# A change to a kernel

A Trainium2 kernel in raw Bass. Each change is traced through the code before it is run; then its result is given, and at the end why.

## The inputs

From the reference program:

~~~python
kernel_name = 'mk_gnn_resnorm_d4_gnn_r8_66ef4c'
~~~

The reference program's inputs, by name, type and shape:

~~~text
x: float32 [6250, 128]
src: int32 [100000]
dst: int32 [100000]
edge_type_32: int32 [100000]
edge_weight: float32 [100000]
L0_gnn_W_lin: float32 [128, 128]
L0_gnn_b_lin: float32 [128]
L0_gnn_W_att: float32 [256, 4]
L0_gnn_b_att: float32 [4]
L1_gnn_W1: float32 [128, 128]
L1_gnn_b1: float32 [128]
L1_gnn_W2: float32 [128, 128]
L1_gnn_b2: float32 [128]
L2_gnn_W_r: float32 [32, 128, 128]
L2_gnn_Wq_w: float32 [128, 128]
L2_gnn_Wq_b: float32 [128]
L2_gnn_Wk_w: float32 [384, 128]
L2_gnn_Wk_b: float32 [128]
L2_gnn_rule_emb: float32 [100, 128]
L2_gnn_bias: float32 [128]
L2_gnn_ln_gamma: float32 [128]
L2_gnn_ln_beta: float32 [128]
L2_gnn_rule_ids: int32 [4]
L3_gnn_W: float32 [128, 128]
L3_gnn_a_src: float32 [128]
L3_gnn_a_dst: float32 [128]
L3_gnn_bias: float32 [128]
~~~

## The kernel

This version passes the check below. Parts that the changes do not touch are left out, as marked.

~~~python
from contextlib import ExitStack
import concourse.bass as bass
from concourse import mybir
P = 128
D = 128
N_NODES = 6250
N_EDGES = 100000
HEADS = 4
TYPES = 32
RULES = 4
NB = 50
NP = P * NB
# ... lines 13 to 18 left out
KRING = 6
# ... lines 20 to 39 left out
class Space:
    def __init__(self, nc, name):
        self.nc, self.name, self.ctx, self.sems = nc, name, ExitStack(), []
# ... lines 43 to 50 left out
    def sb(self, name, shape, dt=F32):
        return self.ctx.enter_context(self.nc.sbuf_tensor(f"{self.name}_{name}", shape, dt))
    def ps(self, name, shape, dt=F32):
        return self.ctx.enter_context(self.nc.psum_tensor(f"{self.name}_{name}", shape, dt))
    def sem(self, name):
        self.sems.append(self.nc.alloc_semaphore(f"{self.name}_{name}"))
        return self.sems[-1]
# ... lines 58 to 61 left out
    return nc.Fori(0, count, engines=(e,), head_slot={e: 0})
def hold(eng, sem, value):
    eng.wait_ge(sem, value)
    eng.nop(nofuse=True)
class Chain:
    def __init__(self, eng, sem):
        self.eng, self.sem, self.n, self.step, self.per, self.k = eng, sem, 0, None, 0, 0
# ... lines 69 to 89 left out
def bc_mid(ap, n):
    return ap.unsqueeze(1).to_broadcast([ap.shape[0], n, ap.shape[1]])
def bc_last(ap, n):
    return ap.unsqueeze(2).to_broadcast([ap.shape[0], ap.shape[1], n])
# ... lines 94 to 126 left out
    def __init__(self, nc, s, g, keys, pay=None):
# ... lines 128 to 143 left out
        for at, (kind, arg, negated) in enumerate(self.steps):
# ... lines 145 to 189 left out
        for at, (kind, _, _) in enumerate(self.steps):
# ... lines 191 to 217 left out
        for at, (kind, _, _) in enumerate(self.steps):
# ... lines 219 to 237 left out
    def __init__(self, nc, s, g, name, raw, turns):
        self.nc, self.g, self.raw, self.turns = nc, g, raw, turns
        self.hi, self.lo = s.sb(name + "hib", [P, NC], BF16), s.sb(name + "lob", [P, NC], BF16)
        self.oh, self.ol = s.sb(name + "oh", [P, RING2, P, TALLY], BF16), s.sb(name + "ol", [P, RING2, NB, TALLY], BF16)
        self.table = s.ps(name + "tally", [P, NB])
        self.offered, self.tallied, self.counted = s.sem(name + "offered"), s.sem(name + "tallied"), s.sem(name + "counted")
        self.batches = NC // TALLY
# ... lines 245 to 279 left out
def sort_by_source(nc, g, a, wide, keys, rows, sjn, raw, count_src, count_dst, src_s, at_dst):
    W8 = D + 2 * HEADS
    groups = [list(range(b, min(b + 3, NB))) for b in range(0, NB, 3)]
    with Space(nc, "sa") as s:
# ... lines 284 to 291 left out
        xT = s.sb("xT", [P, 2, 3, P])
# ... lines 293 to 297 left out
        hi, lo = s.sb("hi", [P, NC]), s.sb("lo", [P, NC])
        tallies = [Tally(nc, s, g, name, raw[:, k], net.turns) for k, name in enumerate(("s", "t"))]
        ready, io, vs, filled = s.sem("ready"), s.sem("io"), s.sem("vs"), s.sem("filled")
        edges, plain, nodes, weights, other, padded = (s.sem(n) for n in ("edges", "plain", "nodes", "weights", "other", "padded"))
# ... lines 302 to 306 left out
        with s.block() as block:
# ... lines 308 to 357 left out
            def _(pe):
# ... lines 359 to 385 left out
                def count(t_):
# ... lines 387 to 467 left out
def sort_by_target(nc, g, a, wide, keys, pay, counts, starts, at_dst, sjn, sj, got, rows, orders, sent):
    with Space(nc, "sd") as s:
        tmp = s.sb("tmp", [P, WIDE], I32)
        back = s.sb("back", [P, NC], I32)
        part = s.sb("part", [P, NC], I32)
        nothing, rowed = s.sb("nothing", [1, W3]), s.sem("rowed")
# ... lines 474 to 476 left out
        hi, lo = s.sb("hi", [P, NC]), s.sb("lo", [P, NC])
# ... lines 478 to 481 left out
        numbered, placed = s.sem("numbered"), s.sem("placed")
        with s.block() as block:
# ... lines 484 to 529 left out
            def _(sp):
# ... lines 531 to 546 left out
                sp.dma_start(g.weight[:], g.sorted_w.rearrange("(p j) -> p j", j=NC)).then_inc(fetched, 16)
# ... lines 548 to 550 left out
class Order:
    def __init__(self, s, name, by_strand=False):
        self.keep = s.sb(name + "keep", [P, NC])
        self.full = s.sb(name + "full", [P, P])
# ... lines 555 to 561 left out
WIDTH, RING, ACCS = 16, 6, 2
BATCHES = [(lo, lo + WIDTH) for lo in range(0, NC - WIDTH, WIDTH)] + [(NC - WIDTH, NC - WIDTH // 2), (NC - WIDTH // 2, NC)]
class Aside:
    def indices(self, v, chain, g, idx):
        return v.tensor_copy(idx[:], g.src[:, 0:NC])
    def psum(self, s):
        pass
    def on_vector(self, eng, chain, k):
        pass
    def on_scalar(self, act, k):
# ... lines 572 to 580 stand in the diff
        wide = weigh.wide
        acc = s.sb("acc", [P, ACCS, WIDTH, wide])
        idx = s.sb("idx", [P, NC], I32)
        aside.psum(s)
        ys, us, es, weighed, summed = s.sem("ys"), s.sem("us"), s.sem("es"), s.sem("weighed"), s.sem("summed")
        indexed = s.sem("indexed")
# ... lines 587 to 594 stand in the diff
            return acc[:, (k - 1) % ACCS, BATCHES[k - 1][1] - BATCHES[k - 1][0] - 1] if k else acc[:, ACCS - 1, WIDTH - 1]
        with s.block() as block:
            @block.vector
            def _(eng):
                v = nc.vector
                chain = Chain(eng, ys)
# ... lines 601 to 610 stand in the diff
                        eng.wait_ge(summed, lo)
                    w.weigh(eng, chain, k, lo, hi, sum_before(k, 0))
                    for u in range(hi - lo):
                        if lo + u:
                            eng.wait_ge(summed, lo + u)
                        v.scalar_tensor_tensor(acc[:, c, u, 0:D], sum_before(k, u)[:, 0:D], w.factor(k, lo, u), msg[:, u],
                                               ALU.mult, ALU.add).then_inc(summed, 1)
                eng.wait_ge(summed, NC)
                v.tensor_copy(g.tail[:, 0], sum_before(len(BATCHES), 0)[:, 0:D])
# ... lines 620 to 631 stand in the diff
                for k, (lo, hi) in enumerate(BATCHES):
# ... lines 633 to 639 stand in the diff
            def _(sp):
                out = prefix[0:EP].rearrange("(p j) f -> p (j f)", j=NC)
                for k, (lo, hi) in enumerate(BATCHES):
                    sp.wait_ge(summed, hi)
                    sp.dma_start(out[:, lo * wide:hi * wide], acc[:, k % ACCS, 0:hi - lo].rearrange("p u f -> p (u f)")).then_inc(stored[k % ACCS], 16)
                for r in range(ACCS):
                    sp.wait_ge(stored[r], 16 * len(range(r, len(BATCHES), ACCS)))
class Online3:
    wide = D + 2
    def __init__(self, sd, ends):
        self.sd, self.ends = sd, ends
# ... lines 651 to 654 left out
        self.rows, self.msg, self.v, self.order, self.weighed = rows, msg, nc.vector, order, weighed
# ... lines 656 to 661 left out
    def start(self, chain):
        v = self.v
        chain.add(v.memset(self.most[:, 0:1], -BIG))
        chain(v.tensor_scalar(self.gap[:], self.order.keep[:], BIG, -BIG, ALU.mult, ALU.add))
    def factor(self, k, lo, u):
        return self.x[:, k % 2, 0, u:u + 1]
    def weigh(self, eng, chain, k, lo, hi, before):
        n, h = hi - lo, k % 2
        v, e, old, d, x = self.v, self.e[:, 0:n], self.old[:, 0:n], self.d[:, h, :, 0:n], self.x[:, h, :, 0:n]
        rows, out, gap, most = self.rows[:, k % RING, 0:n], self.acc[:, k % ACCS, 0:n], self.gap[:, lo:hi], self.most[:, 1 + lo:1 + hi]
# ... lines 672 to 679 left out
        v.tensor_tensor(self.msg[:, 0:n], rows[:, :, 0:D], bc_last(x[:, 1], D), ALU.mult).then_inc(self.weighed, 1)
        chain.add(v.tensor_tensor_scan(out[:, :, D + 1], x[:, 0], x[:, 1], before[:, D + 1:D + 2], ALU.mult, ALU.add))
        eng.wait_ge(self.weighed, k + 1)
    def on_scalar(self, eng, k, n):
        eng.wait_ge(self.us, k + 1)
        self.nc.scalar.activation(self.x[:, k % 2, :, 0:n], self.d[:, k % 2, :, 0:n], ACT.Exp).then_inc(self.es, 1)
STRANDS = 4
STRIDE = NC // STRANDS
ABREAST = WIDTH // STRANDS
TURNS = [(lo, lo + ABREAST) for lo in range(0, STRIDE - ABREAST, ABREAST)] + [(STRIDE - ABREAST, STRIDE - ABREAST // 2), (STRIDE - ABREAST // 2, STRIDE)]
def strands(ap, lo, hi):
    return ap.rearrange("p (c j) -> p c j", c=STRANDS)[:, :, lo:hi]
def by_step(ap):
# ... lines 693 to 699 stand in the diff
        acc = s.sb("acc", [P, ACCS, WIDTH, D])
        keep, kept = s.ps("keep", [P, STRIDE, STRANDS]), s.ps("kept", [P, STRANDS, D])
        idx = s.sb("idx", [P, NC], I32)
        aside.psum(s)
        ys, us, es, weighed, summed = s.sem("ys"), s.sem("us"), s.sem("es"), s.sem("weighed"), s.sem("summed")
        indexed = s.sem("indexed")
# ... lines 706 to 711 stand in the diff
        with s.block() as block:
            @block.vector
            def _(eng):
                v = nc.vector
                chain = Chain(eng, ys)
                aside.indices(v, chain, g, idx).then_inc(indexed, 1)
# ... lines 718 to 726 stand in the diff
                        eng.wait_ge(summed, lo)
                    w.weigh(eng, chain, k, lo, hi)
                    for u in range(hi - lo):
                        if lo + u:
                            eng.wait_ge(summed, lo + u)
                        here = sums(k)[:, :, u]
                        chain(v.tensor_tensor(kept[:], last, bc_last(keep[:, lo + u], D), ALU.mult))
                        v.tensor_tensor(here, kept[:], by_strand(msg[:, 0:STRANDS * (hi - lo)])[:, :, u], ALU.add).then_inc(summed, 1)
                        last = here
                eng.wait_ge(summed, STRIDE)
# ... lines 737 to 748 stand in the diff
                for k, (lo, hi) in enumerate(TURNS):
                    aside.on_pool(pool, k)
                    if k >= RING:
                        hold(pool, weighed, k - RING + 1)
# ... lines 753 to 758 stand in the diff
            def _(sp):
                out = prefix[0:EP].rearrange("(p c j) f -> p c (j f)", c=STRANDS, j=STRIDE)
                for k, (lo, hi) in enumerate(TURNS):
                    for u in range(hi - lo):
                        sp.wait_ge(summed, lo + u + 1)
                        sp.dma_start(out[:, :, (lo + u) * D:(lo + u + 1) * D], sums(k)[:, :, u]).then_inc(stored[k % ACCS], 16)
                for r in range(ACCS):
                    sp.wait_ge(stored[r], 16 * sum(b - a for a, b in TURNS[r::ACCS]))
class Weighed:
    def on_scalar(self, act, k, n):
        pass
    def __init__(self, weight):
        self.weight = weight
    def __call__(self, nc, s, us, es, weighed, rows, msg):
        self.rows, self.msg, self.v, self.weighed = rows, msg, nc.vector, weighed
        self.factors = s.ps("factors", [P, STRIDE, STRANDS])
        return self
    def weigh(self, eng, chain, k, lo, hi):
# ... lines 777 to 779 left out
        rows, msg = by_strand(self.rows[:, k % RING, 0:n, 0:D]), by_strand(self.msg[:, 0:n])
        factor, half = self.factors[:, lo:hi].rearrange("p j c -> p c j"), STRANDS // 2
        chain.add(self.v.tensor_tensor(msg[:, 0:half], rows[:, 0:half], bc_last3(factor[:, 0:half], D), ALU.mult))
        self.v.tensor_tensor(msg[:, half:], rows[:, half:], bc_last3(factor[:, half:], D), ALU.mult).then_inc(self.weighed, 1)
        chain.until()
        eng.wait_ge(self.weighed, k + 1)
class Attended0(Weighed):
    def __init__(self, sj):
        self.sj = sj
# ... lines 789 to 793 left out
        self.rows, self.msg, self.v, self.weighed = rows, msg, nc.vector, weighed
        return self
    def weigh(self, eng, chain, k, lo, hi):
        n = STRANDS * (hi - lo)
        v, a, b, rows, half = self.v, self.a[:, k % 2, 0:n], self.b[:, k % 2, 0:n], self.rows[:, k % RING, 0:n], n // 2
# ... lines 799 to 805 left out
        def weigh(c):
# ... lines 807 to 812 left out
    def on_scalar(self, eng, k, n):
        eng.wait_ge(self.us, k + 1)
        self.nc.scalar.activation(self.b[:, k % 2, 0:n], self.a[:, k % 2, 0:n], ACT.Exp).then_inc(self.es, 1)
class StrandEnds:
    def __init__(self, nc, s, g, order):
        self.nc, self.g, self.order = nc, g, order
        self.run, self.lead, self.own = s.sb("srun", [P, NC]), s.sb("slead", [P, STRANDS]), s.sb("sown", [P, STRANDS])
        self.full, self.ps = s.sb("sfull", [P, STRANDS]), s.ps("sps", [P, P, STRANDS])
        self.gone, self.spread = s.sem("sgone"), s.sem("sspread")
    def on_vector(self, eng, chain):
        v, g, keep, run, lead, own = self.nc.vector, self.g, self.order.keep[:], self.run, self.lead, self.own
# ... lines 824 to 838 left out
    def on_tensor(self, pe):
        pe.wait_ge(self.gone, 1)
        for c in range(STRANDS):
            mm = self.nc.tensor.matmul(self.ps[:, :, c], self.full[:, c:c + 1].to_broadcast([P, P]), self.g.ident[:], start=True, stop=True)
        mm.then_inc(self.spread, 1)
def load_weights(nc, name, pairs):
    with Space(nc, name) as s:
        ld = s.sem("ld")
# ... lines 847 to 860 left out
GROUP = 4
# ... lines 862 to 864 left out
W3 = D + 2
def span(group):
    return slice(group[0], group[-1] + 1)
class Completion:
    def __init__(self, nc, s, g, order, prefix, width, ps):
        self.nc, self.g, self.order, self.prefix = nc, g, order, prefix
        self.ps, self.row, self.shifted = ps, s.sb("leadrow", [P, width]), s.sb("shifted", [P, P])
        self.turned, self.moved, self.back = s.sem("cturned"), s.sem("cmoved"), s.sem("cback")
        self.lead, self.fixed, self.sent, self.cleared = s.sem("clead"), s.sem("cfixed"), s.sem("csent"), s.sem("ccleared")
# ... lines 874 to 881 left out
    def on_tensor(self, pe):
        self.nc.tensor.transpose(self.ps[:, 0], self.g.tail[:, 0], self.g.ident[:]).then_inc(self.turned, 1)
        pe.wait_ge(self.moved, 1)
        self.nc.tensor.transpose(self.ps[:, 1], self.shifted[:], self.g.ident[:]).then_inc(self.back, 1)
    def on_vector(self, eng):
        v = self.nc.vector
        v.memset(self.shifted[:, 0:1], 0.0).then_inc(self.cleared, 1)
        eng.wait_ge(self.cleared, 1)
        eng.wait_ge(self.turned, 1)
        v.tensor_tensor_scan(self.shifted[:, 1:P], self.order.full[:, 0:P - 1], self.ps[:, 0, 0:P - 1], 0.0, ALU.mult, ALU.add).then_inc(self.moved, 1)
        eng.wait_ge(self.lead, 16)
        eng.wait_ge(self.back, 1)
        v.scalar_tensor_tensor(self.row[:], self.ps[:, 1], self.order.keep[:, 0:1], self.row[:], ALU.mult, ALU.add).then_inc(self.fixed, 1)
class StrandCompletion:
    def __init__(self, nc, s, g, order, prefix, ps, back):
        self.nc, self.g, self.order, self.prefix = nc, g, order, prefix
        self.ps, self.back, self.row, self.shifted = ps, back, s.sb("leadrow", [P, STRANDS, D]), s.sb("shifted", [P, P, STRANDS])
        self.turned, self.moved, self.returned = s.sem("cturned"), s.sem("cmoved"), s.sem("cback")
        self.lead, self.fixed, self.sent, self.cleared = s.sem("clead"), s.sem("cfixed"), s.sem("csent"), s.sem("ccleared")
# ... lines 901 to 910 left out
    def on_tensor(self, pe):
        t = self.nc.tensor
        ps = self.ps.rearrange("p u q -> p (u q)").rearrange("p (q c) -> p q c", c=STRANDS)
# ... lines 914 to 920 left out
    def on_vector(self, eng):
        v, n = self.nc.vector, P * STRANDS
        shifted, ps = self.shifted[:].rearrange("p q c -> p (q c)"), self.ps.rearrange("p u q -> p (u q)")
# ... lines 924 to 932 left out
class Norm:
    def __init__(self, nc, s, g, name):
        self.nc, self.g = nc, g
        self.m, self.r = s.sb(name + "m", [P, NB]), s.sb(name + "r", [P, NB])
        self.sq = s.sb(name + "sq", [P, GROUP, D])
        self.asked, self.squared, self.rooted = s.sem(name + "asked"), s.sem(name + "squared"), s.sem(name + "rooted")
# ... lines 939 to 953 left out
    def on_scalar(self, act, k, y):
        self.square(act, k, y)
        self.root(act, k, k)
    def apply(self, eng, chain, k, out, y, done, root=None):
# ... lines 958 to 967 left out
class Residual0(Aside):
    def __init__(self, nc, s, g, rows, some):
        self.nc, self.g, self.xl, self.some = nc, g, rows[:, :, 0:D], some
        self.none, self.part = s.sb("none", [P, NB]), s.sb("xlpart", [P, GROUP, D])
    def on_vector(self, eng, chain, k):
        v = self.nc.vector
        k -= 20
        if k == -1:
            chain(v.tensor_scalar(self.none[:], self.some[:], -1.0, 1.0, ALU.mult, ALU.add))
        if 0 <= k < len(GROUPS):
            b, n = span(GROUPS[k]), len(GROUPS[k])
            chain(v.tensor_tensor(self.part[:, 0:n], self.xl[:, b], bc_last(self.none[:, b], D), ALU.mult))
            chain(v.tensor_tensor(self.g.x[:, b], self.g.x[:, b], self.part[:, 0:n], ALU.add))
def tail0(nc, g, O):
    with Space(nc, "l0y") as s:
# ... lines 983 to 986 left out
        got = [s.sem(f"got{k}") for k in range(len(GROUPS))]
        with s.block() as block:
# ... lines 989 to 996 left out
            def _(eng):
# ... lines 998 to 1000 left out
                for i in range(len(GROUPS) + 1):
                    if i < len(GROUPS):
                        b = span(GROUPS[i])
                        eng.wait_ge(got[i], 16 * len(GROUPS[i]))
# ... lines 1005 to 1014 left out
            def _(sp):
                for group in GROUPS:
                    sp.wait_ge(normed, group[-1] + 1)
                    sp.dma_start(by_nodes(g.table1)[:, span(group)], g.x[:, span(group)]).then_inc(stored, 16)
                sp.wait_ge(stored, 16 * len(GROUPS))
class Tables2(Aside):
    def __init__(self, nc, s, g, a, wr):
        self.nc, self.g, self.a, self.wr = nc, g, a, wr
        self.wall, self.ball = s.sb("wall", [P, WALL]), s.sb("ball", [P, QROW])
        self.w1, self.w2, self.b1, self.b2 = s.sb("w1", [P, D]), s.sb("w2", [P, D]), s.sb("b1", [P, 1]), s.sb("b2", [P, D])
        self.wk2, self.wk3, self.kb, self.bqc = s.sb("wk2", [P, D]), s.sb("wk3", [P, D]), s.sb("kb", [P, 1]), s.sb("bqc", [P, 1])
        self.ids, self.rows = s.sb("ids", [RULES, 1], I32), s.sb("rows", [RULES, D])
        self.hr, self.rT, self.wqT = s.sb("hr", [P, TYPES]), s.sb("rT", [P, RULES]), s.sb("wqT", [P, D])
        self.krv = s.sb("krv", [P, TYPES + RULES])
        self.loads = 16 * 13
# ... lines 1030 to 1037 stand in the diff
            return
        loads = [(self.ids[:], a["L2_gnn_rule_ids"].rearrange("(k o) -> k o", o=1)),
                 (self.wall[:, 0:D], a["L2_gnn_Wq_w"]), (self.wall[:, QROW:WALL], a["L2_gnn_Wk_w"][0:D, :]),
                 (self.wk2[:], a["L2_gnn_Wk_w"][D:2 * D, :]), (self.wk3[:], a["L2_gnn_Wk_w"][2 * D:3 * D, :]),
                 (self.kb[:], a["L2_gnn_Wk_b"].rearrange("(k o) -> k o", o=1)), (self.bqc[:], a["L2_gnn_Wq_b"].rearrange("(k o) -> k o", o=1)),
# ... lines 1043 to 1045 left out
        for dst, src in loads:
            act.dma_start(dst, src).then_inc(self.ld, 16)
    def on_pool(self, pool, k):
        if k == 20:
            pool.wait_ge(self.ld, self.loads)
            self.nc.gpsimd.indirect_dma_start(out=self.rows[:], out_offset=None, in_=self.a["L2_gnn_rule_emb"],
                                              in_offset=bass.IndirectOffsetOnAxis(ap=self.ids[:, 0:1], axis=0)).then_inc(self.got, 16)
    def on_vector(self, eng, chain, k):
        v = self.nc.vector
        if k == 24:
            eng.wait_ge(self.ld, self.loads)
            chain(v.tensor_reduce(self.hr[:], self.wr[:], AX, ALU.add))
            v.tensor_scalar(self.hr[:], self.hr[:], 1.0 / D, None, ALU.mult).then_inc(self.avg, 1)
        if k == 28:
            eng.wait_ge(self.m1, 1)
            v.tensor_copy(self.rT[:], self.p1[:, 0, 0:RULES]).then_inc(self.a1, 1)
            v.tensor_copy(self.wqT[:], self.p1[:, 1]).then_inc(self.a1, 1)
        if k == 32:
            eng.wait_ge(self.m2, 1)
            v.tensor_scalar(self.krv[:, 0:TYPES], self.p2[:, 0:TYPES], self.kb[:, 0:1], None, ALU.add).then_inc(self.a2, 1)
            v.tensor_copy(self.krv[:, TYPES:TYPES + RULES], self.p2[:, TYPES:TYPES + RULES]).then_inc(self.a2, 1)
        if k == 36:
# ... lines 1068 to 1086 stand in the diff
        agg, qn = s.sb("agg", [P, NB, D]), s.sb("qn", [P, NB, QROW])
        kn = agg
        tp = [s.ps(f"tp{h}", [P, GROUP, P]) for h in range(2)]
        ph, py = s.ps("ph", [P, GROUP, P]), s.ps("py", [P, GROUP, P])
        qk = [s.ps(f"qk{u}", [P, WALL]) for u in range(GROUP)]
# ... lines 1092 to 1097 left out
        got = [s.sem(f"got{k}") for k in range(n)]
        with s.block() as block:
# ... lines 1100 to 1109 left out
            def _(pe):
                t = nc.tensor
                def score(j, us):
                    for u in us:
                        if u < len(GROUPS[j]):
# ... lines 1115 to 1118 left out
                            t.matmul(qk[u][:], xT[:, b, :], tab.wall[:], start=True, stop=True).then_inc(scored, 1)
# ... lines 1120 to 1231 left out
class Tables3(Aside):
    def __init__(self, nc, s, g, a):
        self.nc, self.g, self.a = nc, g, a
        self.w, self.wT, self.att = s.sb("w", [P, W3]), s.sb("wT", [P, D]), s.sb("att", [P, 2])
        self.bias2, self.gamma, self.beta, self.bias3 = (s.sb(n, [P, D]) for n in ("bias2", "gamma", "beta", "bias3"))
        self.ld, self.m1, self.a1, self.m2 = (s.sem(n) for n in ("ld", "m1", "a1", "m2"))
        self.loads = 16 * 7
    def psum(self, s):
        self.p = s.ps("p", [P, 2, P])
    def on_scalar(self, act, k):
        a = self.a
        if k:
            return
        loads = [(self.w[:, 0:D], a["L3_gnn_W"]), (self.att[:, 0:1], a["L3_gnn_a_src"].rearrange("(k o) -> k o", o=1)),
                 (self.att[:, 1:2], a["L3_gnn_a_dst"].rearrange("(k o) -> k o", o=1)), (self.bias2[:], row_bc(a["L2_gnn_bias"])),
                 (self.gamma[:], row_bc(a["L2_gnn_ln_gamma"])), (self.beta[:], row_bc(a["L2_gnn_ln_beta"])), (self.bias3[:], row_bc(a["L3_gnn_bias"]))]
        for dst, src in loads:
            act.dma_start(dst, src).then_inc(self.ld, 16)
    def on_vector(self, eng, chain, k):
        v = self.nc.vector
        if k == 24:
            eng.wait_ge(self.ld, self.loads)
            eng.wait_ge(self.m1, 1)
            v.tensor_copy(self.wT[:], self.p[:, 0]).then_inc(self.a1, 1)
# ... lines 1256 to 1262 stand in the diff
        pe.wait_ge(self.a1, 1)
        t.matmul(self.p[:, 1, 0:2], self.wT[:], self.att[:], start=True, stop=True).then_inc(self.m2, 1)
def tail2(nc, g, O, tab, hn, sd):
    n = len(GROUPS)
    with Space(nc, "l2y") as s:
        agg, z = s.sb("agg", [P, NB, D]), s.sb("z", [P, 3, GROUP, D])
        wide, init, first = s.sb("wide", [P, NC, 2]), s.sb("init", [P, W3]), s.sb("first", [P, 1], I32)
        xT = s.sb("xT", [P, 2, GROUP, P])
# ... lines 1271 to 1275 left out
        got = [s.sem(f"got{k}") for k in range(n)]
        with s.block() as block:
            @block.gpsimd
            def _(pool):
                done.on_pool(pool)
                fetch_groups(nc, g.prefix, O.dst, agg, got)
                for b in range(NB):
                    pool.wait_ge(ready, b + 1)
                    nc.gpsimd.indirect_dma_start(out=g.spread_3, out_offset=bass.IndirectOffsetOnAxis(ap=O.dst.start_i[:, b:b + 1], axis=0),
                                                 in_=hn[:, b, D:W3], in_offset=None).then_inc(sent, 16)
# ... lines 1286 to 1364 left out
class Completion3(Completion):
    def __init__(self, nc, s, g, order, prefix, ends, ps, rows_ps):
        super().__init__(nc, s, g, order, prefix, W3, ps)
        self.ends, self.rows_ps = ends, rows_ps
        self.pre, self.carry = s.sb("pre", [P, 6, P]), s.sb("carry", [P, 4, P])
        self.top, self.f = s.sb("ctop", [P, 4]), s.sb("cf", [P, 4])
        self.asked, self.made, self.asked2, self.made2, self.vs = (s.sem(n) for n in ("casked", "cmade", "casked2", "cmade2", "cvs"))
    def on_tensor(self, pe):
# ... lines 1373 to 1380 left out
    def on_scalar(self, act):
        act.wait_ge(self.asked, 1)
        self.nc.scalar.activation(self.pre[:, 4:6], self.pre[:, 2:4], ACT.Exp).then_inc(self.made, 1)
        act.wait_ge(self.asked2, 1)
        self.nc.scalar.activation(self.f[:, 0:2], self.top[:, 2:4], ACT.Exp).then_inc(self.made2, 1)
    def on_vector(self, eng):
        v, order, carry, pre, row, top, f = self.nc.vector, self.order, self.carry, self.pre, self.row, self.top, self.f
        chain = Chain(eng, self.vs)
# ... lines 1389 to 1421 left out
class Own3(Aside):
    def __init__(self, nc, s, hn):
        self.nc, self.hn, self.own = nc, hn, s.sb("own", [P, NB])
    def on_vector(self, eng, chain, k):
        if k == 20:
            v, own = self.nc.vector, self.own[:]
            chain(v.tensor_tensor(own, self.hn[:, :, D], self.hn[:, :, D + 1], ALU.add))
            chain(v.scalar_tensor_tensor(own, own, 0.2, own, ALU.mult, ALU.max))
def tail3(nc, g, O, tab, hn, own, ends, out):
    n = len(GROUPS)
    with Space(nc, "l3y") as s:
# ... lines 1433 to 1437 left out
        got = [s.sem(f"got{k}") for k in range(n)]
# ... lines 1439 to 1508 left out
    def __init__(self, nc, s, g, name, count, start, off):
        self.nc, self.g, self.count, self.start, self.off = nc, g, count, start, off
        self.upto = s.sb(name + "upto", [P, NB])
        self.tot, self.offd = s.sem(name + "tot"), s.sem(name + "offd")
    def on_vector(self, eng, chain):
        v = self.nc.vector
        v.tensor_tensor_scan(self.upto[:], self.g.ones[:, 0:NB], self.count, 0.0, ALU.mult, ALU.add).then_inc(self.tot, 1)
        eng.wait_ge(self.tot, 1)
        eng.wait_ge(self.offd, 1)
        chain(v.tensor_tensor(self.upto[:], self.upto[:], self.count, ALU.subtract))
        chain(v.tensor_scalar(self.start, self.upto[:], self.off, None, ALU.add))
    def on_tensor(self, pe):
        pe.wait_ge(self.tot, 1)
        self.nc.tensor.matmul(self.off, self.g.after[:], self.upto[:, NB - 1:NB], start=True, stop=True).then_inc(self.offd, 1)
class Marks:
    def __init__(self, nc, s, g, name, key, order):
        self.nc, self.g, self.key, self.order = nc, g, key, order
        self.edge, self.row = s.sb(name + "edge", [P, 2]), s.sb(name + "row", [1, P])
        self.ps, self.nbr = s.ps(name + "ps", [P, 2, P]), s.ps(name + "nbr", [P, 1])
        self.a1, self.a2, self.a3, self.m1, self.m2, self.m3 = (s.sem(name + n) for n in ("a1", "a2", "a3", "m1", "m2", "m3"))
# ... lines 1529 to 1540 left out
    def on_tensor(self, pe):
        t = self.nc.tensor
        pe.wait_ge(self.a1, 1)
        t.matmul(self.ps[0:1, 0], self.edge[:, 0:1], self.g.ident[:], start=True, stop=True).then_inc(self.m1, 1)
        pe.wait_ge(self.a2, 1)
        t.matmul(self.nbr[:], self.row[:], self.g.ones[0:1, 0:1], start=True, stop=True).then_inc(self.m2, 1)
        pe.wait_ge(self.a3, 1)
        t.matmul(self.ps[:, 1], self.edge[:, 1:2].to_broadcast([P, P]), self.g.ident[:], start=True, stop=True).then_inc(self.m3, 1)
# ... lines 1549 to 1581 left out
QUAD, PAIR, MASKS = 4, 2, 8
# ... lines 1583 to 1590 left out
        self.key, self.hi, self.lo = key[:, 0:LOOKED], hi[:, 0:LOOKED], lo[:, 0:LOOKED]
        self.minus = s.sb("lminus", [P, 1])
        self.sq = net.mask[:].rearrange("p t (u q) -> p t u q", u=QUAD)
        self.hot = hot.rearrange("p (t u q) -> p t u q", t=2, u=QUAD)
        self.mask, self.prod = s.sb("lmask", [P, 2, MASKS, NB]), s.sb("lprod", [P, 2, PAIR, NB, HEADS])
        self.cast, self.found = net.turn, net.pturn
        self.dug, self.spread, self.squared, self.marked, self.looked, self.masked, self.picked, self.kept = (
            s.sem("l" + n) for n in ("dug", "spread", "squared", "marked", "looked", "masked", "picked", "kept"))
# ... lines 1599 to 1664 left out
class CarryStats:
    def __init__(self, nc, s, g, order, ends):
        self.nc, self.g, self.order, self.ends = nc, g, order, ends
        bank = s.ps("cbank", [P, 2 * (P + HEADS)])
        self.ps = bank[0:HEADS, 0:2 * P].rearrange("p (t q) -> p t q", t=2)
# ... lines 1670 to 1682 left out
    def on_tensor(self, pe):
# ... lines 1684 to 1691 left out
    def on_scalar(self, act):
        act.wait_ge(self.asked, 1)
        self.nc.scalar.activation(self.pre[:, 4:6], self.pre[:, 2:4], ACT.Exp).then_inc(self.made, 1)
        act.wait_ge(self.asked2, 1)
        self.nc.scalar.activation(self.f[:], self.f[:], ACT.Exp).then_inc(self.made2, 1)
# ... lines 1697 to 1702 left out
    def on_vector(self, eng, chain):
# ... lines 1704 to 1726 left out
def source_softmax(nc, g, O, rows, sj, got, src_s, so, sent, sj_d):
    n = len(GROUPS)
    with Space(nc, "st") as s:
# ... lines 1730 to 1732 left out
        both, x = s.sb("both", [P, NC + 1, 8]), s.sb("x", [P, 2, FETCHED[1], HEADS])
        ends, nodes = s.sb("ends", [P, 8]), s.sb("nodes", [P, NB, 8])
# ... lines 1735 to 1742 left out
        with s.block() as block:
# ... lines 1744 to 1821 left out
            def _(sp):
                sp.dma_start(by_nodes(g.table0)[:, :, 0:D + HEADS], rows[:, :, 0:D + HEADS]).then_inc(half, 16)
                for k, (table, wide) in enumerate(((g.spread_s, si), (g.spread_0, wide0))):
                    sp.wait_ge(sent[k], 16 * NB)
                    sp.dma_start(wide[:], table[0:EP, :].rearrange("(p j) w -> p j w", j=NC)).then_inc(loaded[k], 16)
# ... lines 1827 to 1840 left out
class Beside(Aside):
    def __init__(self, one, two):
        self.one, self.two = one, two
# ... lines 1844 to 1848 left out
    def on_vector(self, eng, chain, k):
        self.one.on_vector(eng, chain, k)
        self.two.on_vector(eng, chain, k)
    def on_scalar(self, act, k):
        self.one.on_scalar(act, k)
        self.two.on_scalar(act, k)
# ... lines 1855 to 1863 stand in the diff
        self.key, self.same, self.gap = s.sb("key", [P, NC]), s.sb("same", [P, NC + 1]), s.sb("gap", [P, NC + 1])
        self.lead, self.trail = s.sb("lead", [P, NC]), s.sb("trail", [P, NC])
        self.lead_gap, self.trail_gap = s.sb("leadgap", [P, NC]), s.sb("trailgap", [P, NC])
        self.most = attn
        self.fwd, self.bwd, self.ex = (s.sb(n, [P, RULES, NC]) for n in ("fwd", "bwd", "ex"))
        self.edge, self.last = s.sb("edge", [P, 2]), s.sb("last", [P, 2, RULES])
        self.row, self.full, self.run = s.sb("row", [1, 2, P]), s.sb("full", [RULES, 2, P]), s.sb("run", [RULES, 2, P])
        self.gone, self.turned, self.asked, self.made = (s.sem(n) for n in ("agone", "aturned", "aasked", "amade"))
    def psum(self, s):
        self.rows, self.cols = s.ps("arows", [RULES, 4, P]), s.ps("acols", [P, 8, RULES])
# ... lines 1874 to 1876 left out
    def on_vector(self, eng, chain, k):
# ... lines 1878 to 1880 left out
        fwd, bwd, ex, row, full, run, rows, cols = self.fwd, self.bwd, self.ex, self.row, self.full, self.run, self.rows, self.cols
        keep, back = same[:, 0:NC], same[:, 1:NC + 1]
        edge, last, base, qv, most = self.edge, self.last, self.base, self.qv, self.most
# ... lines 1884 to 1923 left out
        eng.wait_ge(self.asked, RULES)
# ... lines 1925 to 1949 left out
        chain(v.tensor_tensor(most[:], fwd[:, 0], fwd[:, 1], ALU.add))
        chain(v.tensor_scalar(self.attn, most[:], 1.0 / RULES, None, ALU.mult))
    def on_scalar(self, act, k):
        if k:
            return
# ... lines 1955 to 1961 stand in the diff
            mm = t.matmul(rows[0:1, k], edge[:, k:k + 1], g.ident[:], start=True, stop=True)
        mm.then_inc(self.turned, 1)
        pe.wait_ge(self.gone, 2)
        for k in range(2):
            mm = t.matmul(cols[:, k, 0:1], self.row[:, k], g.ones[0:1, 0:1], start=True, stop=True)
# ... lines 1967 to 1984 left out
def scores_and_projections(nc, name, g, order, base, qv, xT, wr):
# ... lines 1986 to 1989 left out
    with Space(nc, name) as s:
# ... lines 1991 to 1995 left out
        part = s.sb("part", [P, 2, n])
# ... lines 1997 to 1999 left out
        bank = [s.ps(f"bank{h}", [P, 2, wide]) for h in range(2)]
# ... lines 2001 to 2005 left out
        got, zgot = [s.sem(f"got{r}") for r in range(KRING)], [s.sem(f"zgot{h}") for h in range(2)]
        with s.block() as block:
# ... lines 2008 to 2050 left out
            def _(act):
                table = g.proj.rearrange("(p b r) f -> p b (r f)", b=NB, r=TYPES)
                for i in range(NB):
                    for k in range(pairs):
# ... lines 2055 to 2059 left out
                        if k % 2:
                            act.wait_ge(copied, m + 1)
                            c = slice(2 * (k - 1) * wide, 2 * (k + 1) * wide)
                            act.dma_start(table[:, i, c], proj[:, c]).then_inc(stored[h], 16)
# ... lines 2064 to 2066 left out
            def _(pool):
# ... lines 2068 to 2072 left out
                for k, (lo, hi) in enumerate(turns):
                    if k >= KRING:
                        hold(pool, used, k - KRING + 1)
                    for u in range(hi - lo):
                        for c in range(STRANDS):
                            j = c * STRIDE + lo + u
                            nc.gpsimd.indirect_dma_start(out=krow[:, k % KRING, c * (hi - lo) + u, :], out_offset=None, in_=g.table_k,
                                                         in_offset=bass.IndirectOffsetOnAxis(ap=idx[:, j:j + 1], axis=0)).then_inc(got[k % KRING], 16)
# ... lines 2081 to 2088 left out
def layers1_to_3(nc, g, O, a, out):
    with Space(nc, "l3") as t3:
        tab3 = Tables3(nc, t3, g, a)
        with Space(nc, "l2") as s:
            base, qv = s.sb("base", [P, NC]), s.sb("qv", [P, RULES, NC])
            front = Space(nc, "l2o").__enter__()
            xT = front.sb("xT", [P, NB, D])
# ... lines 2096 to 2102 stand in the diff
            attn = s.sb("attn", [P, NC])
            with Space(nc, "l2b") as q:
                attention = Attention(nc, q, g, base[:], qv[:], attn[:])
                sum_strands(nc, "l2z", g, O.dst, g.proj, g.prefix, D, Weighed(attn[:]), Beside(attention, tab3))
# ... lines 2107 to 2115 stand in the diff
def kernel_body(nc, a, out, layers=4):
    with Space(nc, "g") as s:
        g, O = Shared(), Shared()
        def dram(name, shape, dt=F32):
            return nc.dram_tensor(name, shape, dt, kind="Internal").ap()
# ... lines 2121 to 2125 left out
        g.table0, g.table1 = dram("table0", (NP, ROW0)), dram("table1", (NP, D))
        g.table3 = dram("table3", (NP, W3))
        g.table_q, g.table_k, g.proj = dram("table_q", (NP, QROW)), dram("table_k", (NP, D)), dram("proj", (NP * TYPES, D))
        g.prefix, g.prefix3 = dram("prefix", (EP + 1 + STRANDS * P, D)), dram("prefix3", (EP + 1 + P, W3))
        g.x = s.sb("x", [P, NB, D])
        g.zmat, g.ones, g.iota, g.ident, g.after = (s.sb(n, [P, P]) for n in ("zmat", "ones", "iota", "ident", "after"))
        g.part, g.eps, g.tail, g.signs = s.sb("part", [P, 1]), s.sb("eps", [P, 1]), s.sb("tail", [P, STRANDS, D]), s.sb("signs", [P, 8])
        g.src, g.dst = s.sb("src", [P, NC + 16]), s.sb("dst", [P, NC + 16])
        g.type, g.weight = s.sb("type", [P, NC]), s.sb("weight", [P, NC])
        O.dst = Order(s, "do", True)
        with Space(nc, "first") as f:
            rows, sjn, sj = f.sb("rows", [P, NB, ROW0]), f.sb("sjn", [P, NB, HEADS]), f.sb("sj", [P, NC, HEADS])
# ... lines 2138 to 2140 left out
            got = [f.sem(f"got{c}") for c in range(2)]
# ... lines 2142 to 2177 left out
~~~

## The check

Each version is built for the chip and then run in the instruction-level simulator with its race detector on. The run must end, and the outputs must be finite and agree with the reference within bounds. A version can fail by a data race, a semaphore race, a deadlock, NaN or inf, wrong values, a read of memory that it has not written, or a refusal by the build. The simulator fills memory that was never written with NaN and refuses most reads of bytes that still belong to an earlier tile.

## Change 1, to the kernel above

~~~diff
--- before.py
+++ after.py
@@ -572,9 +572,64 @@
         pass
     def on_pool(self, pool, k):
         pass
-    def on_tensor(self, pe):
+    def on_tensor(self, pe, k):
         pass
-def sum_messages(nc, name, g, order, table, prefix, width, weigh, aside):
+def halved(hot):
+    return [hot[:, 0:NB // 2], hot[:, NB // 2:NB]]
+class Picks:
+    def __init__(self, nc, s, g, nodes, hot, columns):
+        self.nc, self.g, self.nodes, self.hot, self.columns = nc, g, nodes, hot, columns
+        self.count, self.parts, at = len(columns), [], 0
+        for piece in hot:
+            self.parts.append((at, min(at + piece.shape[1], NB)))
+            at += piece.shape[1]
+        self.base, self.names = s.sb("pbase", [P, 1]), s.sb("pnames", [P, NB])
+        self.code, self.found = s.ps("pcode", [P, P]), s.ps("pfound", [P, nodes.shape[2]])
+        self.coded, self.hotted, self.summed, self.placed = (s.sem("p" + n) for n in ("coded", "hotted", "summed", "placed"))
+    def start(self, chain):
+        v = self.nc.vector
+        chain(v.tensor_scalar(self.base[:], self.g.part[:], float(NB), None, ALU.mult))
+        chain(v.tensor_scalar(self.names[:], self.g.iota[:, 0:NB], self.base[:, 0:1], None, ALU.add))
+    def on_vector(self, eng, k):
+        if k >= self.count:
+            return
+        eng.wait_ge(self.coded, k + 1)
+        n = len(self.parts)
+        for i, (lo, hi) in enumerate(self.parts):
+            if k:
+                eng.wait_ge(self.summed, n * (k - 1) + i + 1)
+            self.nc.vector.tensor_tensor(self.hot[i][:, 0:hi - lo], bc_mid(self.code[:], hi - lo), bc_last(self.names[:, lo:hi], P),
+                                         ALU.is_equal).then_inc(self.hotted, 1)
+    def landed(self, eng, k):
+        if k < self.count:
+            eng.wait_ge(self.placed, k + 1)
+    def name(self, k):
+        j = self.columns[k]
+        self.nc.tensor.matmul(self.code[:], self.g.src[:, j:j + 1].to_broadcast([P, P]), self.g.ident[:],
+                              start=True, stop=True).then_inc(self.coded, 1)
+    def on_tensor(self, pe, k):
+        if k >= self.count:
+            return
+        if k == 0:
+            self.name(0)
+        else:
+            pe.wait_ge(self.placed, k)
+        n = len(self.parts)
+        for i, (lo, hi) in enumerate(self.parts):
+            pe.wait_ge(self.hotted, n * k + i + 1)
+            for b in range(lo, hi):
+                mm = self.nc.tensor.matmul(self.found[:], self.hot[i][:, b - lo], self.nodes[:, b], start=b == 0, stop=b == NB - 1)
+            mm.then_inc(self.summed, 1)
+        if k + 1 < self.count:
+            self.name(k + 1)
+    def on_scalar(self, act, k, slot, weighed):
+        if k >= self.count:
+            return
+        act.wait_ge(self.summed, len(self.parts) * (k + 1))
+        if k >= RING:
+            act.wait_ge(weighed, k - RING + 1)
+        self.nc.scalar.copy(slot, self.found[:]).then_inc(self.placed, 1)
+def sum_messages(nc, name, g, order, table, prefix, width, weigh, aside, spot):
     with Space(nc, name) as s:
         rows = s.sb("rows", [P, RING, WIDTH, width])
         msg = s.sb("msg", [P, WIDTH, D])
@@ -587,8 +642,9 @@
         got = [s.sem(f"got{r}") for r in range(RING)]
         stored = [s.sem(f"sto{r}") for r in range(ACCS)]
         w = weigh(nc, s, us, es, weighed, order, rows, msg, acc)
+        picks = Picks(nc, s, g, *spot, [hi - 1 for lo, hi in BATCHES if hi - lo == WIDTH])
         def landed(k):
-            return 16 * sum(hi - lo for lo, hi in BATCHES[k % RING:k + 1:RING])
+            return 16 * sum(BATCHES[m][1] - BATCHES[m][0] - (m < picks.count) for m in range(k % RING, k + 1, RING))
         def sum_before(k, u):
             if u:
                 return acc[:, k % ACCS, u - 1]
@@ -601,10 +657,14 @@
                 aside.indices(v, chain, g, idx).then_inc(indexed, 1)
                 chain(v.memset(acc[:, ACCS - 1], 0.0))
                 w.start(chain)
+                picks.start(chain)
+                picks.on_vector(eng, 0)
                 for k, (lo, hi) in enumerate(BATCHES):
                     c = k % ACCS
                     aside.on_vector(eng, chain, k)
+                    picks.on_vector(eng, k + 1)
                     eng.wait_ge(got[k % RING], landed(k))
+                    picks.landed(eng, k)
                     if k >= ACCS:
                         eng.wait_ge(stored[c], (k // ACCS) * 16)
                     if lo:
@@ -620,12 +680,16 @@
                 w.end(sum_before(len(BATCHES), 0))
             @block.tensor
             def _(pe):
-                aside.on_tensor(pe)
+                for k in range(len(BATCHES)):
+                    picks.on_tensor(pe, k)
+                    aside.on_tensor(pe, k)
             @block.scalar
             def _(act):
+                picks.on_scalar(act, 0, rows[:, 0, WIDTH - 1], weighed)
                 for k, (lo, hi) in enumerate(BATCHES):
                     aside.on_scalar(act, k)
                     w.on_scalar(act, k, hi - lo)
+                    picks.on_scalar(act, k + 1, rows[:, (k + 1) % RING, WIDTH - 1], weighed)
             @block.gpsimd
             def _(pool):
                 pool.wait_ge(indexed, 1)
@@ -633,7 +697,7 @@
                     aside.on_pool(pool, k)
                     if k >= RING:
                         hold(pool, weighed, k - RING + 1)
-                    for u in range(hi - lo):
+                    for u in range(hi - lo - (k < picks.count)):
                         nc.gpsimd.indirect_dma_start(out=rows[:, k % RING, u, :], out_offset=None, in_=table,
                                                      in_offset=bass.IndirectOffsetOnAxis(ap=idx[:, lo + u:lo + u + 1], axis=0)).then_inc(got[k % RING], 16)
             @block.sync
@@ -693,7 +757,7 @@
     return ap.rearrange("p (c j) -> p j c", c=STRANDS)
 def by_strand(ap):
     return ap.rearrange("p (c u) f -> p c u f", c=STRANDS)
-def sum_strands(nc, name, g, order, table, prefix, width, weigh, aside):
+def sum_strands(nc, name, g, order, table, prefix, width, weigh, aside, spot=None):
     with Space(nc, name) as s:
         rows = s.sb("rows", [P, RING, WIDTH, width])
         msg = s.sb("msg", [P, WIDTH, D])
@@ -706,6 +770,12 @@
         got = [s.sem(f"got{r}") for r in range(RING)]
         stored = [s.sem(f"sto{r}") for r in range(ACCS)]
         w = weigh(nc, s, us, es, weighed, rows, msg)
+        full = sum(hi - lo == ABREAST for lo, hi in TURNS)
+        picks = Picks(nc, s, g, *spot, [(STRANDS - 1) * STRIDE + TURNS[k][1] - 1 for k in range(full)]) if spot else None
+        def picked(k):
+            return 1 if picks and k < picks.count else 0
+        def landed(k):
+            return 16 * sum(STRANDS * (TURNS[m][1] - TURNS[m][0]) - picked(m) for m in range(k % RING, k + 1, RING))
         def sums(k):
             lo, hi = TURNS[k]
             return by_strand(acc[:, k % ACCS, 0:STRANDS * (hi - lo)])
@@ -718,9 +788,16 @@
                 chain.add(v.memset(acc[:, ACCS - 1], 0.0))
                 chain(v.tensor_copy(keep[:], by_step(order.keep[:])))
                 last = by_strand(acc[:, ACCS - 1])[:, :, ABREAST - 1]
+                if picks:
+                    picks.start(chain)
+                    picks.on_vector(eng, 0)
                 for k, (lo, hi) in enumerate(TURNS):
                     aside.on_vector(eng, chain, k)
-                    eng.wait_ge(got[k % RING], 16 * STRANDS * sum(b - a for a, b in TURNS[k % RING:k + 1:RING]))
+                    if picks:
+                        picks.on_vector(eng, k + 1)
+                    eng.wait_ge(got[k % RING], landed(k))
+                    if picks:
+                        picks.landed(eng, k)
                     if k >= ACCS:
                         eng.wait_ge(stored[k % ACCS], 16 * sum(b - a for a, b in TURNS[k % ACCS:k:ACCS]))
                     if lo:
@@ -737,12 +814,19 @@
                 v.tensor_copy(g.tail[:], last)
             @block.tensor
             def _(pe):
-                aside.on_tensor(pe)
+                for k in range(len(TURNS)):
+                    if picks:
+                        picks.on_tensor(pe, k)
+                    aside.on_tensor(pe, k)
             @block.scalar
             def _(act):
+                if picks:
+                    picks.on_scalar(act, 0, rows[:, 0, WIDTH - 1], weighed)
                 for k, (lo, hi) in enumerate(TURNS):
                     aside.on_scalar(act, k)
                     w.on_scalar(act, k, STRANDS * (hi - lo))
+                    if picks:
+                        picks.on_scalar(act, k + 1, rows[:, (k + 1) % RING, WIDTH - 1], weighed)
             @block.gpsimd
             def _(pool):
                 pool.wait_ge(indexed, 1)
@@ -753,6 +837,8 @@
                     for u in range(hi - lo):
                         for c in range(STRANDS):
                             j = c * STRIDE + lo + u
+                            if picked(k) and j == picks.columns[k]:
+                                continue
                             nc.gpsimd.indirect_dma_start(out=rows[:, k % RING, c * (hi - lo) + u, :], out_offset=None, in_=table,
                                                          in_offset=bass.IndirectOffsetOnAxis(ap=idx[:, j:j + 1], axis=0)).then_inc(got[k % RING], 16)
             @block.sync
@@ -1030,8 +1116,9 @@
         self.ld, self.got, self.avg, self.m1, self.a1, self.m2, self.a2, self.m3 = (
             s.sem(n) for n in ("ld", "tgot", "avg", "m1", "a1", "m2", "a2", "m3"))
     def psum(self, s):
-        self.p1, self.p2 = s.ps("p1", [P, 2, P]), s.ps("p2", [P, TYPES + RULES])
-        self.p3 = s.ps("p3", [P, 2, TYPES + RULES])
+        bank, n = s.ps("p", [P, 2 * P + 3 * (TYPES + RULES)]), TYPES + RULES
+        self.p1, self.p2 = bank[:, 0:2 * P].rearrange("p (k q) -> p k q", k=2), bank[:, 2 * P:2 * P + n]
+        self.p3 = bank[:, 2 * P + n:].rearrange("p (k t) -> p k t", k=2)
     def on_scalar(self, act, k):
         a = self.a
         if k:
@@ -1068,19 +1155,22 @@
             eng.wait_ge(self.m3, 1)
             v.tensor_copy(self.wall[:, D:QROW], self.p3[:, 0])
             v.tensor_copy(self.ball[:, D:QROW], self.p3[:, 1])
-    def on_tensor(self, pe):
+    def on_tensor(self, pe, k):
         t = self.nc.tensor
-        pe.wait_ge(self.ld, self.loads)
-        pe.wait_ge(self.got, 16)
-        t.transpose(self.p1[:, 0, 0:RULES], self.rows[:], self.g.ident[0:RULES, 0:RULES])
-        t.transpose(self.p1[:, 1], self.wall[:, 0:D], self.g.ident[:]).then_inc(self.m1, 1)
-        pe.wait_ge(self.avg, 1)
-        pe.wait_ge(self.a1, 2)
-        t.matmul(self.p2[:, 0:TYPES], self.wk2[:], self.hr[:], start=True, stop=True)
-        t.matmul(self.p2[:, TYPES:TYPES + RULES], self.wk3[:], self.rT[:], start=True, stop=True).then_inc(self.m2, 1)
-        pe.wait_ge(self.a2, 2)
-        t.matmul(self.p3[:, 0], self.wqT[:], self.krv[:], start=True, stop=True)
-        t.matmul(self.p3[:, 1], self.bqc[:, 0:1].to_broadcast([P, P]), self.krv[:], start=True, stop=True).then_inc(self.m3, 1)
+        if k == 25:
+            pe.wait_ge(self.ld, self.loads)
+            pe.wait_ge(self.got, 16)
+            t.transpose(self.p1[:, 0, 0:RULES], self.rows[:], self.g.ident[0:RULES, 0:RULES])
+            t.transpose(self.p1[:, 1], self.wall[:, 0:D], self.g.ident[:]).then_inc(self.m1, 1)
+        if k == 29:
+            pe.wait_ge(self.avg, 1)
+            pe.wait_ge(self.a1, 2)
+            t.matmul(self.p2[:, 0:TYPES], self.wk2[:], self.hr[:], start=True, stop=True)
+            t.matmul(self.p2[:, TYPES:TYPES + RULES], self.wk3[:], self.rT[:], start=True, stop=True).then_inc(self.m2, 1)
+        if k == 33:
+            pe.wait_ge(self.a2, 2)
+            t.matmul(self.p3[:, 0], self.wqT[:], self.krv[:], start=True, stop=True)
+            t.matmul(self.p3[:, 1], self.bqc[:, 0:1].to_broadcast([P, P]), self.krv[:], start=True, stop=True).then_inc(self.m3, 1)
 def tail1(nc, g, O, tab, xT):
     n = len(GROUPS)
     with Space(nc, "l1y") as s:
@@ -1256,7 +1346,9 @@
         if k == 28:
             eng.wait_ge(self.m2, 1)
             v.tensor_copy(self.w[:, D:W3], self.p[:, 1, 0:2])
-    def on_tensor(self, pe):
+    def on_tensor(self, pe, k):
+        if k:
+            return
         t = self.nc.tensor
         pe.wait_ge(self.ld, self.loads)
         t.transpose(self.p[:, 0], self.w[:, 0:D], self.g.ident[:]).then_inc(self.m1, 1)
@@ -1855,9 +1947,9 @@
     def on_pool(self, pool, k):
         self.one.on_pool(pool, k)
         self.two.on_pool(pool, k)
-    def on_tensor(self, pe):
-        self.one.on_tensor(pe)
-        self.two.on_tensor(pe)
+    def on_tensor(self, pe, k):
+        self.one.on_tensor(pe, k)
+        self.two.on_tensor(pe, k)
 class Attention(Aside):
     def __init__(self, nc, s, g, base, qv, attn):
         self.nc, self.g, self.base, self.qv, self.attn = nc, g, base, qv, attn
@@ -1955,7 +2047,9 @@
         for r in range(RULES):
             act.wait_ge(self.asked, r + 1)
             self.nc.scalar.activation(self.ex[:, r], self.ex[:, r], ACT.Exp).then_inc(self.made, 1)
-    def on_tensor(self, pe):
+    def on_tensor(self, pe, k):
+        if k:
+            return
         t, g, rows, cols, edge, last = self.nc.tensor, self.g, self.rows, self.cols, self.edge, self.last
         pe.wait_ge(self.gone, 1)
         for k in range(2):
@@ -2096,7 +2190,7 @@
             wr = front.sb("wr", [P, TYPES, D])
             with Space(nc, "l2a") as q:
                 tab2 = Tables2(nc, q, g, a, wr)
-                sum_strands(nc, "l1z", g, O.dst, g.table1, g.prefix, D, Weighed(g.weight[:]), tab2)
+                sum_strands(nc, "l1z", g, O.dst, g.table1, g.prefix, D, Weighed(g.weight[:]), tab2, (g.x, halved(xT)))
                 tail1(nc, g, O, tab2, xT)
             scores_and_projections(nc, "l2s", g, O.dst, base, qv, xT, wr[:].rearrange("p r o -> p (r o)"))
             front.__exit__(None, None, None)
@@ -2107,9 +2201,10 @@
         with Space(nc, "l3h") as s:
             hn, sd = s.sb("hn", [P, NB, W3]), s.sb("sd", [P, NC])
             ends = s.sb("ends", [P, 2])
+            hot = s.sb("hot", [P, NB, P])
             tail2(nc, g, O, tab3, hn, sd[:])
             own = Own3(nc, s, hn)
-            sum_messages(nc, "l3z", g, O.dst, g.table3, g.prefix3, W3, Online3(sd, ends[:]), own)
+            sum_messages(nc, "l3z", g, O.dst, g.table3, g.prefix3, W3, Online3(sd, ends[:]), own, (hn, halved(hot)))
             tail3(nc, g, O, tab3, hn, own.own, ends, out)
 class Shared:
     pass
~~~

### Trace

1. Hunks in order.
 - `Aside.on_tensor` gains `k`. `halved` and `Picks` are new: SBUF `pbase`, `pnames`; PSUM `pcode`, `pfound`; semaphores `pcoded`, `photted`, `psummed`, `pplaced`.
 - `sum_messages` takes `spot`, changes `landed`, adds calls on four engines, and the pool skips the last gather of a full batch.
 - `sum_strands` gets the same, with `spot=None` allowed.
 - `Tables2.psum` packs `p1`, `p2`, `p3` into one tensor; its PE work splits over k = 25, 29, 33.
 - `Tables3`, `Beside` and `Attention` take `k`.
 - Layer 1 passes `(g.x, halved(xT))`; layer 3 adds `hot` and passes `(hn, halved(hot))`.

2. Sizes. `NC` is not printed. 100000/128 rounds up to 782 and `STRANDS` must divide it, so 784 is the likely value. Then `STRIDE` = 196, `TURNS` has 48 turns of 4 plus two of 2, and `BATCHES` has 48 of 16 plus two of 8. `picks.count` is 48 in both functions.

3. Does the arithmetic select the right row? `name` has stationary [k,m] = src[k,j] and moving ident, so code[m,n] = src[n,j]. `names[m,b]` = 50m + b. `hot[m,b,n]` is 1 where src[n] = 50m + b. The 50 matmuls give found[n] = nodes[m,b], a one-hot sum with `start` at b=0 and `stop` at b=49. `g.proj` uses the `(p b r)` order, which fits 50p + b; the body of `by_nodes` is left out. Table1 is stored from `g.x` in `tail0`, so the values match. Indices below 6400 are exact in fp32.

4. Does the skipped gather match the filled slot? Strands, k=0: column 3*196+4-1 = 591, c=3, u=3, slot 3*4+3 = 15 = `WIDTH - 1`. For k=47, hi=192, column 779, again slot 15. k=48 has no pick and all 8 gathers are issued. Messages, k=0: the pool issues u=0..14 and the pick takes column 15. Slot and column agree.

5. `got` counts. Slot 0 at k=0: 15 gathers, 240, and `landed(0)` = 16*15 = 240. At k=6 both give 480. At k=48 (strands) slot 0 holds m=0,6,...,42,48: 8*15+8 = 128 gathers, 2048, and `landed` computes the same. Equal.

6. Picks handshake, k=0. PE `name(0)` gives coded 1; DVE waits 1 and writes both halves, hotted 1 and 2; PE waits 1, then 2, giving summed 1 and 2, then `name(1)` gives coded 2. Scalar waits summed 2 and copies, placed 1. For k=1, DVE waits coded 2, then summed 1 for half 0 and summed 2 for half 1. PE waits placed 1 before overwriting `found`, and hotted 3. At k=47 DVE waits coded 48, summed 93 and 94; PE waits placed 47; scalar waits summed 96. Could `name(k+1)` overwrite `code` while DVE reads it? It is issued after the waits on both `hotted` values of pick k, so both reads are complete.

7. Slot reuse. Pick 6 goes to `rows[:, 0, 15]`. Scalar waits `weighed` 1, meaning batch 0's message multiply is done. In `Weighed` two multiplies read rows and the second carries `weighed`; the Trainium skill states VectorE's queue is strict FIFO, and the first is chained with `chain.until()` before turn 0 ends. A relaxed start could be suspected for the first multiply, but the pool's gather into that ring slot rests on the same increment, and the second multiply is issued behind the first. For `Online3` the score reads stand in left-out lines; their exponent is used by the final multiply, so they feed it. Readers of slot 15 wait `placed` k+1. The scalar copy touches bytes that no gather of that batch names.

8. Deadlock across engines, middle k. DVE trip k waits coded k+2, which needs PE step k, which needs placed k. That is scalar's copy of pick k-1, behind `w.on_scalar(k-2)`, which DVE fed in trip k-2. Scalar's own `weighed` demand is k-6, already met. DVE then waits placed k+1, from scalar after `w.on_scalar(k-1)`, fed in trip k-1. No cycle.

9. Tables2 schedule. PE step 25 needs the hot halves of pick 25, made in DVE trip 24 after the `avg` block. Pool's `tgot` comes at k=20. m1 is therefore reachable before DVE trip 28, whose `aside.on_vector` precedes `picks.on_vector(29)`. PE step 29 needs a1=2 and pick 29, both in trip 28; m2 serves trip 32. Step 33 needs a2=2 from trip 32; m3 serves trip 36. Scalar issues the loads at k=0 after pick 0, which depends on none of them. Closed.

10. One-bank packing. p1 takes 1024 bytes, p2 144, p3 288: 1456 bytes, within 2 KiB. PE writes p2 after a1=2, when both reads of p1 are over; it writes p3 after a2=2, when both reads of p2 are over. `start=True` clears bits of completed groups only. No two engines meet in the bank.

11. PSUM total for layer 1, whole banks: keep 2, kept 1, factors 2, tables 1, code 1, found 1 = 8 exactly. The earlier form had 2+1+2+3 = 8, and layer 2 needs keep 2, kept 1, factors 2, arows 1, acols 1, tab3 1 = 8. So the banks fit. Layer 3 adds two banks beside whatever `Online3` holds; those lines are left out.

12. SBUF in layer 3. `hot` adds 25600 bytes. Globals come to about 47 KB, hn, sd and hot about 55 KB, rows 49920, msg 8192, acc 16640, idx 3136, and the Online3 buffers about 10 KB: roughly 190 KB against about 208 KiB. Room remains.

13. Operand rules. The compare has one PSUM input (`code`) and one SBUF input, output in SBUF; the Trainium skill's PSUM page forbids only two PSUM tensor inputs. Stationary is 128 columns, moving 128 or 130, output 520 bytes at most. ScalarE may read PSUM. GpSimd touches no PSUM.

14. Unwritten or NaN data? The matmul reads every node row, so a NaN in padding nodes 6250..6399 would spread as 0*NaN, which the gather avoided. `tail0` stores all groups of `g.x` over all 128 partitions, and normalisation runs over whole groups. The initial fill of the padding is left out. `hn` has the same question. `xT` is fully written by the compare before PE reads it and is free until `tail1`. `base` is complete before `names` through `chain`.

15. Signatures. Every printed aside subclass takes `(pe, k)`. Attention and Tables3 run at k=0 in the old order; nothing follows them on PE in layer 2, since picks is None.

16. Forecast: no printed line yields a race, cycle or wrong row. The riskiest new access is the scalar write of slot 15, closed by `act.wait_ge(weighed, k - RING + 1)` and `picks.landed(eng, k)`. Residual risk lies in padding rows of `g.x` and `hn` and in unseen PSUM use. A pass is expected.

Verdict before the run: it passes the check (chance of passing: 80 in 100).

### Result

The version passed the check.

## Why change 1 passed

A near version failed with a data race:

~~~text
PsumBankConflict: PSUM bank conflict (core 0): DVE READ(l1z_pcode) and the earlier PE WRITE(l1z_pcode) both use PSUM bank 6, partitions 0-31, and nothing orders them: the earlier instruction is PE instruction #2568 and engine DVE is only synchronized with PE instructions through #2567.
Prior Instruction I-16110 :  PE Matmult out=[dt.float32@l1z_pcode_set+128:[[256, 128], [1, 128]]] in=[dt.float32@g_ident_set:[[128, 128], [1, 128]], dt.float32@g_src_set+595:[[800, 128], [0, 128]]] start_tensor_calc=True stop_tensor_calc=True tile_size=(128, 128) tile_position=(0, 0)  update:S[l1z_pcoded]++1
[cut]
~~~

From that version to this one (the hunks that bear on the fault; one other is left out):

~~~diff
--- before.py
+++ after.py
@@ -585,5 +585,5 @@
             at += piece.shape[1]
         self.base, self.names = s.sb("pbase", [P, 1]), s.sb("pnames", [P, NB])
-        self.code, self.found = s.ps("pcode", [P, 2, P]), s.ps("pfound", [P, 2, nodes.shape[2]])
+        self.code, self.found = s.ps("pcode", [P, P]), s.ps("pfound", [P, nodes.shape[2]])
         self.coded, self.hotted, self.summed, self.placed = (s.sem("p" + n) for n in ("coded", "hotted", "summed", "placed"))
     def start(self, chain):
@@ -599,5 +599,5 @@
             if k:
                 eng.wait_ge(self.summed, n * (k - 1) + i + 1)
-            self.nc.vector.tensor_tensor(self.hot[i][:, 0:hi - lo], bc_mid(self.code[:, k % 2], hi - lo), bc_last(self.names[:, lo:hi], P),
+            self.nc.vector.tensor_tensor(self.hot[i][:, 0:hi - lo], bc_mid(self.code[:], hi - lo), bc_last(self.names[:, lo:hi], P),
                                          ALU.is_equal).then_inc(self.hotted, 1)
     def landed(self, eng, k):
@@ -606,5 +606,5 @@
     def name(self, k):
         j = self.columns[k]
-        self.nc.tensor.matmul(self.code[:, k % 2], self.g.src[:, j:j + 1].to_broadcast([P, P]), self.g.ident[:],
+        self.nc.tensor.matmul(self.code[:], self.g.src[:, j:j + 1].to_broadcast([P, P]), self.g.ident[:],
                               start=True, stop=True).then_inc(self.coded, 1)
     def on_tensor(self, pe, k):
@@ -613,15 +613,14 @@
         if k == 0:
             self.name(0)
-            self.name(1)
-        if k >= 2:
-            pe.wait_ge(self.placed, k - 1)
+        else:
+            pe.wait_ge(self.placed, k)
         n = len(self.parts)
         for i, (lo, hi) in enumerate(self.parts):
             pe.wait_ge(self.hotted, n * k + i + 1)
             for b in range(lo, hi):
-                mm = self.nc.tensor.matmul(self.found[:, k % 2], self.hot[i][:, b - lo], self.nodes[:, b], start=b == 0, stop=b == NB - 1)
+                mm = self.nc.tensor.matmul(self.found[:], self.hot[i][:, b - lo], self.nodes[:, b], start=b == 0, stop=b == NB - 1)
             mm.then_inc(self.summed, 1)
-        if k + 2 < self.count:
-            self.name(k + 2)
+        if k + 1 < self.count:
+            self.name(k + 1)
     def on_scalar(self, act, k, slot, weighed):
         if k >= self.count:
~~~

The easiest place to break is the PSUM bank of `pcode`: PE writes each pick's names there and DVE compares them there. The version has one `self.code` and issues `self.name(k + 1)` only after `pe.wait_ge(self.hotted, n * k + i + 1)` has been met for both halves. For pick 0 these are `hotted` 1 and 2, so both DVE reads are complete. DVE reads again only after `eng.wait_ge(self.coded, k + 1)`, which for pick 1 is `coded` 2.

The near version kept two copies in `[P, 2, P]`, 1024 bytes in one bank, and issued `self.name(0)` and `self.name(1)` back to back. DVE waits for `coded` 1 and reads half 0 while `name(1)` may be writing half 1. The message shows this: the write is at `l1z_pcode_set+128` from `g_src_set+595`, the column of pick 1 (591 + 4), and DVE is synchronized only through #2567, likely `name(0)`. The later `self.name(k + 2)` had the same exposure against the read of pick k+1 (not run).

The rule is in the message and on the Trainium skill's PSUM page: two engines may not touch one bank and quadrant at once, even at disjoint columns.

The trace in hindsight. The forecast was right. Step 6 decided it: it asks whether `name(k+1)` can overwrite `code` during a DVE read, and closes that with the waits on both `hotted` values. Because the whole bank is quiet then, the same waits exclude the bank conflict. Step 1 miscounts: the diff of `sum_messages` adds `picks` calls on three engines (vector, tensor, scalar), and the pool only shortens its loop by `(k < picks.count)`; nothing later rests on that count. The likely `NC` of 784 in step 2 is borne out by the message's row length 800, since `src` is `NC + 16` wide. Step 7 on the score reads of `Online3`, steps 11 and 12 on its PSUM and SBUF, and step 14 on padding rows rested on left-out lines. The result settles the space and NaN doubts for the build and these inputs, and the simulator found no race in slot 15; it proves nothing about the chip.

To carry over. When a PE-to-DVE handoff through PSUM is double-buffered or issued ahead, check whether both halves share a bank: a wait that protects only the half being read leaves the write to the other half as a conflict.
